# A change to a kernel

A Trainium2 kernel in raw Bass. Each change is traced through the code before it is run; then its result is given, and at the end why.

## The inputs

The reference program's inputs, by name, type and shape:

~~~text
x: float32 [32, 512, 64, 64]
L0_conv_conv1_w: float32 [128, 512]
L0_conv_bn1_g: float32 [128]
L0_conv_bn1_b: float32 [128]
L0_conv_bn1_m: float32 [128]
L0_conv_bn1_v: float32 [128]
L0_conv_q_w: float32 [64, 128]
L0_conv_bnq_g: float32 [64]
L0_conv_bnq_b: float32 [64]
L0_conv_bnq_m: float32 [64]
L0_conv_bnq_v: float32 [64]
L0_conv_k_w: float32 [16, 128]
L0_conv_v_w: float32 [32, 128]
L0_conv_bnv_g: float32 [32]
L0_conv_bnv_b: float32 [32]
L0_conv_bnv_m: float32 [32]
L0_conv_bnv_v: float32 [32]
L0_conv_emb: float32 [16, 15, 15]
L0_conv_bn2_g: float32 [128]
L0_conv_bn2_b: float32 [128]
L0_conv_bn2_m: float32 [128]
L0_conv_bn2_v: float32 [128]
L0_conv_conv3_w: float32 [512, 128]
L0_conv_bn3_g: float32 [512]
L0_conv_bn3_b: float32 [512]
L0_conv_bn3_m: float32 [512]
L0_conv_bn3_v: float32 [512]
~~~

## The kernel

This version passes the check below. Parts that the changes do not touch are left out, as marked.

~~~python
from contextlib import ExitStack
import concourse.bass as bass
from concourse.bass import OrderedEngineSet
from concourse import mybir
F32 = mybir.dt.float32
BF16 = mybir.dt.bfloat16
ALU = mybir.AluOpType
ACT = mybir.ActivationFunctionType
AX_X = mybir.AxisListType.X
P = 128
EPS = 1e-5
GROUPS = 32
R = 15
PAD = (R - 1) // 2
CHUNK = 1024
HALF = 512
NPART = 3
SPLIT = [(0, 0), (0, 1), (0, 2), (1, 0), (1, 1), (2, 0)]
NG = len(SPLIT)
BLK = 8
WROWS = 21
WCOLS = 22
TROWS = 6 * WROWS
UNITS = 6
TILE_OF = [0, 1, 2, 1, 2, 3]
HALF_OF = [0, 0, 0, 1, 1, 1]
VSLOT = [0, 1, 2, 0]
NS = 8
GUARD = 8
BY_DVE = {0: (5, 7), 1: (1, 3, 5), 2: (1, 3), 3: (3,), 4: (3,), 5: (1, 3, 5, 7)}
ACT_SLOTS = [(u, s) for u in range(UNITS) for s in range(NS) if s not in BY_DVE[u]]
DVE_SLOTS = [(u, s) for u in range(UNITS) for s in range(NS) if s in BY_DVE[u]]
STATS_AT = {1: (0, 0, 0, 0, 2, 2, 2, 2), 2: (1, 1, 1, 2, 1, 1, 2, 1), 3: (2, 2, 2, 2, 2, 2, 2, 0)}
X_AFTER = [0, 8, 14, 20]
VEC_TILES = [0, 2, 3, 6, 9, 12, 15]
POOL_TILES = [n for n in range(16) if n not in VEC_TILES]
NVEC, NPOOL = len(VEC_TILES), len(POOL_TILES)
HEAD = 1
def front_only():
    return ["gm", "gv", "c0", "nb", "c1", "q0", "k0", "c2", "q1", "k1", "c3", "q2", "k2", "q3", "k3", "cl", "cp"]
def lead_names():
    return [f"w0.{s}" for s in range(NS)] + ["r0", "r1"]
def mix_names():
    order = ["c0", "nb", "c1", "q0", "k0", "o0.0", "o0.1", "c2", "q1", "k1", "o0.2", "o0.3", "c3", "q2", "k2", "q3", "k3",
             "o1.0", "o1.1", "o1.2", "o1.3", "cl", "o2.0", "cp", "o2.1", "o2.2", "o2.3"]
    lead = lead_names()
    for t in range(4):
        order += [f"o3.{t}", lead[t]]
    return order + lead[4:]
def lam_names():
    return [f"w{u}.{s}" for u in range(1, UNITS) for s in range(NS)]
def placed(order, first=0):
    out, n = {}, first
    for name in order:
        if name[0] == "w":
            out[name] = int(name[3:]) % 2
        elif name[0] == "r":
            out[name] = int(name[1])
        elif name in ("gm", "gv"):
            out[name] = 1
        elif name.startswith("o3"):
            out[name] = 2 + int(name[3:]) % 2
        elif name == "cp":
            out[name] = out["cl"]
        else:
            out[name] = n % 4
            n += 1
    return out
def lambda_block(nc, x, w1, bn1, wq, bnq, wk, wv, bnv, emb, bn2, w3, bn3, out):
    B, C, H, W = x.shape
    N = H * W
    CT = C // P
    MID = w1.shape[0]
    QC = wq.shape[0]
    DK = wk.shape[0]
    DV = wv.shape[0]
    HEADS = QC // DK
    KV = DV + DK
    NCH = N // CHUNK
    NXB = W // BLK
    NYB = H // BLK
    XM = 10
    WPAD = W + 2 * PAD
    PT = N // P
    CPG = C // GROUPS
    KG = DK * NG
    ROW = NYB * DV
    PIX = BLK * BLK
    assert MID == P and HEADS * DV == P and DV == 32 and NCH == 4 and CT == 4 and HEADS == 4 and PIX == 64
    xv = x.rearrange("b (c p) h w -> b p c (h w)", p=P)
    ov = out.rearrange("b (c p) h w -> b p c (h w)", p=P)
    ctx = ExitStack()
    with ctx:
        def sb(name, shape, dt=F32):
            return ctx.enter_context(nc.sbuf_tensor(name, shape, dt))
        def sem(name):
            return ctx.enter_context(nc.semaphore(name))
        X = sb("X", [P, NCH, CT, CHUNK])
        region = sb("region", [P, 2 * 8192])
        Qt = sb("Qt", [P, HEADS * N], BF16)
        V = sb("V", [P, 3, NXB, ROW])
        S = sb("S", [P, HEADS, HALF])
# ... lines 103 to 111 left out
        E14 = sb("E14", [KG, 36], BF16)
        kS = sb("kS", [P, PT, DK])
        vbias = sb("vbias", [P, DV])
        st = sb("st", [P, CT, 2 * NCH, 6])
# ... lines 116 to 128 left out
        bcur = sb("bcur", [P, CT])
# ... lines 130 to 135 left out
        qD = nc.dram_tensor("q_parts", (QC, NPART, N), BF16, kind="Internal").ap()
        vD = nc.dram_tensor("v_windows", (WPAD, WROWS, ROW), F32, kind="Internal").ap()
        hD = nc.dram_tensor("lambda_sums", (2, NCH, DV, HEADS, HALF), F32, kind="Internal").ap()
        vR = nc.dram_tensor("v_rest", (WPAD, ROW), F32, kind="Internal").ap()
        Q = Qt[0:KG, :].rearrange("p (hc n b) -> p hc n b", hc=HEADS * NCH, n=PIX)
        Qg = Qt[0:KG, :].rearrange("p (h c n b) -> p h c n b", h=HEADS, c=NCH, n=PIX)
        low = Qt[96:96 + WCOLS, :].bitcast(F32)
        Vrem = low[:, 0:NXB * ROW].rearrange("p (xb r) -> p xb r", xb=NXB)
        Wrem = low[:, 2048:4096].rearrange("p (u h b n) -> p u h b n", u=2, h=HEADS, b=64)
        rep = low[0:DK, 4096:4096 + KG]
        clS = low[0:DK, 4096 + KG:4096 + KG + DV]
        Wt = region[:, :].rearrange("p (u h b n) -> p u h b n", u=2, h=HEADS, b=64)
        vS = region[:, 0:PT * DV].rearrange("p (n c) -> p n c", c=DV)
        o1 = 8192
        h1 = region[:, o1:o1 + 2048].rearrange("p (u n) -> p u n", u=2)
        T = [S[:, 0:2, :].rearrange("p h n -> p (h n)"), S[:, 2:4, :].rearrange("p h n -> p (h n)"), h1[:, 0, :], h1[:, 1, :]]
        q0 = region[0:QC, o1 + 2048:o1 + 4096].bitcast(BF16)
        q12 = region[QC:2 * QC, o1 + 2048:o1 + 6144].bitcast(BF16).rearrange("p (a n) -> p a n", a=2)
        vX = region[0:W, o1 + 4096:o1 + 4096 + BLK * XM * DV].rearrange("p (r m v) -> p r m v", r=BLK, m=XM)
        r1 = region[QC:2 * QC, o1 + 6144:o1 + 8192].rearrange("p (u n) -> p u n", u=2)
        o = 0
        w1r = region[:, o:o + C]; o += C
# ... lines 158 to 161 left out
        ident = region[:, o:o + P]; o += P
        rep0 = region[0:DK, o:o + KG].rearrange("k (a g) -> k a g", g=NG); o += KG
        six = region[0:DK, o:o + 2 * NG].rearrange("k (i g) -> k i g", g=NG); o += 2 * NG
        RR = R * R
        emb6 = region[0:KG, o:o + RR]; o += RR
# ... lines 167 to 169 left out
        ring = [ctx.enter_context(nc.psum_tensor(f"ring{i}", [P, CHUNK], F32)) for i in range(4)]
        def bank_of(k):
            return ring[2 + k // 2][:, (k % 2) * HALF:(k % 2 + 1) * HALF]
        setup_in = sem("setup_in")
        setup_mask = sem("setup_mask")
# ... lines 175 to 225 left out
        half_sum = sem("half_sum")
        half_relu = sem("half_relu")
        pool_out = sem("pool_out")
        dve_link = sem("dve_link")
# ... lines 230 to 232 left out
        out_done = [sem(f"out_done{j}") for j in range(NCH)]
        q_out = [sem(f"q_out{j}") for j in range(NCH)]
        q_in = [sem(f"q_in{j}") for j in range(NCH)]
        v_out = sem("v_out")
        v_in = [sem(f"v_in{t}") for t in range(4)]
# ... lines 238 to 240 left out
        PRO = front_only() + lead_names()
        LAM = lam_names()[:-4] + ["gm"] + lam_names()[-4:-2] + ["gv"] + lam_names()[-2:]
        LAM_END = lam_names()
        MIX = mix_names()
        END = [f"o{n // 4}.{n % 4}" for n in range(16)]
        AT_PRO = placed(PRO)
        AT_MIX = placed(MIX)
        AT_LAM = placed(LAM)
        AT_LAM_END = placed(LAM_END)
        AT_END = {name: n % 4 for n, name in enumerate(END)}
        def moved(name, im):
            if name[0] == "w":
                at = (int(name[1]), int(name[3:]))
                if at in ACT_SLOTS:
                    return [(w_by_act, im * len(ACT_SLOTS) + ACT_SLOTS.index(at) + 1)]
                return [(w_by_dve, im * len(DVE_SLOTS) + DVE_SLOTS.index(at) + 1)]
            if name == "acc2":
                return [(sum_by_act, im * 4 + 3), (sum_by_dve, im * 4 + 3)]
            if name == "acc3":
                return [(sum_by_act, im * 4 + 4), (sum_by_dve, im * 4 + 4)]
            if name[0] == "o":
                n = int(name[1]) * CT + int(name[3:])
                if n in POOL_TILES:
                    return [(half_sum, im * NPOOL + HEAD + POOL_TILES.index(n) + 1)]
                return [(out_ready, im * NVEC + HEAD + VEC_TILES.index(n) + 1)]
            if name in ("gm", "gv", "nb", "r0", "r1", "cl", "cp"):
                s = {"gm": gmean_ready, "gv": gvar_ready, "nb": nb1_ready, "r0": rem_by_act, "r1": rem_by_dve,
                     "cl": cl_ready, "cp": clp_ready}[name]
                return [(s, im + 1)]
            return [({"c": h1_ready, "q": r1_ready, "k": vs_ready}[name[0]], im * NCH + int(name[1]) + 1)]
        def prior(order, at, before):
            holds, out = dict(before), {}
            for name in order:
                out[name] = holds.get(at[name])
                holds[at[name]] = name
            return out
        LAST_LEAD = {0: "r0", 1: "r1"}
        BEFORE_PRO = prior(PRO, AT_PRO, {})
        BEFORE_LAM = prior(LAM, AT_LAM, LAST_LEAD)
        BEFORE_LAM_END = prior(LAM_END, AT_LAM_END, LAST_LEAD)
        BEFORE_MIX = prior(MIX, AT_MIX, {0: "w5.6", 1: "w5.7", 2: "acc2", 3: "acc3"})
        BEFORE_END = prior(END, AT_END, {0: "w5.6", 1: "w5.7", 2: "acc2", 3: "acc3"})
        def image_of(name, b):
            if name[0] in "oa" or (name[0] == "w" and name[1] != "0"):
                return b
            return b + 1
        def image_lam(name, b):
            return b + 1 if name in ("gm", "gv") else b
        block = ctx.enter_context(nc.Block())
        @block.sync
        def _(sp):
            def load_x(im, j):
                sp.dma_start(X[:, j, :, :], xv[im, :, :, j * CHUNK:(j + 1) * CHUNK]).then_inc(x_in[j], 16)
            def reload(b, j):
                sp.dma_start(X[:, j, :, :], xv[b, :, :, j * CHUNK:(j + 1) * CHUNK]).then_inc(res_in[j], 16)
            def store_q(im, j):
                sp.wait_ge(qparts_ready, im * NCH + j + 1)
                cols = slice(j * CHUNK, (j + 1) * CHUNK)
                sp.dma_start(qD[:, 0, cols], q0[:, cols]).then_inc(q_out[j], 16)
                sp.dma_start(qD[:, 1:NPART, cols], q12[:, :, cols]).then_inc(q_out[j], 16)
            def load_q(im, j):
                sp.wait_ge(q_out[j], im * 32 + 32)
                for g, (a, _e) in enumerate(SPLIT):
                    dst = bass.AP(Qt, g * (HEADS * N) + j * CHUNK, [[NG * HEADS * N, DK], [N, HEADS], [1, CHUNK]])
                    sp.dma_start(dst, qD[:, a, j * CHUNK:(j + 1) * CHUNK].rearrange("(h k) n -> k h n", k=DK))\
                        .then_inc(q_in[j], 16)
            def store_v(im):
                sp.wait_ge(vpad_ready, im * 3 + 3)
                sp.wait_ge(vx_ready, im * (3 * NCH) + 3 * NCH)
                for a, n in ((0, 8), (8, 8), (16, 5)):
                    sp.dma_start(vD[PAD:PAD + W, a:a + n, :],
                                 vX[:, 0:n, a // BLK:a // BLK + NYB, :].rearrange("x r m v -> x r (m v)"))\
                        .then_inc(v_out, 16)
                sp.dma_start(vR[PAD:PAD + W, :], vX[:, 5, 2:2 + NYB, :].rearrange("x m v -> x (m v)"))\
                    .then_inc(v_out, 16)
            def load_v(im):
                sp.wait_ge(v_out, im * 64 + 64)
                for t in range(3):
                    src = bass.AP(vD.tensor, t * TROWS * ROW, [[ROW, P], [BLK * WROWS * ROW, NXB], [1, ROW]])
                    sp.dma_start(V[:, t, :, :], src).then_inc(v_in[t], 16)
                sp.dma_start(Vrem, bass.AP(vR.tensor, 0, [[ROW, WCOLS], [BLK * ROW, NXB], [1, ROW]])).then_inc(vrem_in, 16)
            def load_v3(b):
                sp.wait_ge(first_done, b + 1)
                for p0, n, col in ((0, 84, 18), (84, 42, 4)):
                    src = bass.AP(vD.tensor, col * WROWS * ROW, [[ROW, n], [BLK * WROWS * ROW, NXB], [1, ROW]])
                    sp.dma_start(V[p0:p0 + n, 0, :, :], src).then_inc(v_in[3], 16)
            def shuffle(b, i):
                sp.wait_ge(sum_by_act, b * 4 + 2 * i + 2)
                sp.wait_ge(sum_by_dve, b * 4 + 2 * i + 2)
                sp.dma_start(hD[i].rearrange("c v h n -> (c v) (h n)"), S[:, :, :].rearrange("p h n -> p (h n)"))\
                    .then_inc(h_out[i], 16)
                sp.wait_ge(h_out[i], b * 16 + 16)
                for h in range(HEADS):
                    sp.dma_start(h2[h * DV:(h + 1) * DV, :, i, :], hD[i, :, :, h, :].rearrange("c v n -> v c n"))\
                        .then_inc(h_in[i], 16)
            def store_out(b, n):
                j, t = divmod(n, CT)
                if n in POOL_TILES:
                    sp.wait_ge(pool_out, b * NPOOL + HEAD + POOL_TILES.index(n) + 1)
                else:
                    sp.wait_ge(out_ready, b * NVEC + HEAD + VEC_TILES.index(n) + 1)
                sp.dma_start(ov[b, :, t, j * CHUNK:(j + 1) * CHUNK], X[:, j, t, :]).then_inc(out_done[j], 16)
            for j in range(NCH):
                sp.sem_inc(out_done[j], HEAD)
# ... lines 345 to 350 left out
            emb_at = o - 2 * 128 - 2 * RR
            for g in range(NG):
                dst = bass.AP(region, g * 16384 + emb_at, [[NG * 16384, DK], [1, RR]])
                sp.dma_start(dst, emb.rearrange("k a b -> k (a b)")).then_inc(setup_in, 16)
            sp.wait_ge(setup_pool, 1)
            for n, (bn, size) in enumerate([(bn1, MID), (bn2, P), (bnq, QC), (bnv, DV)]):
                for a in range(4):
                    sp.dma_start(par[0:size, a, n:n + 1],
# ... lines 359 to 375 left out
            for j in range(NCH):
                store_q(0, j)
                load_q(0, j)
            store_v(0)
            load_v(0)
            def lam(b, last):
                if not last:
                    for j in range(NCH):
                        sp.wait_ge(out_done[j], b * (16 * CT) + HEAD)
                        if j:
                            sp.sem_inc(x_turn, 1)
                            sp.wait_ge(w_full, b * (UNITS * NS) + NS + X_AFTER[j])
                            sp.sem_inc(x_turn, 1)
                        load_x(b + 1, j)
                        if j == 1:
                            load_v3(b)
                else:
                    load_v3(b)
                shuffle(b, 0)
                shuffle(b, 1)
            with nc.Fori(0, B - 1, engines=OrderedEngineSet([sp.engine]), hint_back_edge=True,
                         head_slot={sp.engine: 0}) as b:
                lam(b, False)
                store_q(b + 1, 0)
                load_q(b + 1, 0)
                store_out(b, 0)
                store_out(b, 1)
                store_q(b + 1, 1)
                load_q(b + 1, 1)
                store_out(b, 2)
                store_q(b + 1, 2)
                store_out(b, 3)
                store_q(b + 1, 3)
                load_q(b + 1, 2)
                load_q(b + 1, 3)
                store_v(b + 1)
                for n in range(4, 8):
                    store_out(b, n)
                load_v(b + 1)
                for n in range(8, 16):
                    store_out(b, n)
            e = B - 1
            for j in range(NCH):
                sp.wait_ge(out_done[j], e * (16 * CT) + HEAD)
                reload(e, j)
            lam(e, True)
            for n in range(16):
                store_out(e, n)
            for j in range(NCH):
                sp.wait_ge(out_done[j], B * 16 * CT + HEAD)
        N_SETUP_IN = 16 * (5 + NG + 16 + 4 * CT)
        @block.tensor
        def _(pe):
            def take(at, before, name, image, b):
                last = before[name]
                if last is not None:
                    for s, value in moved(last, image(last, b)):
                        pe.wait_ge(s, value)
                return ring[at[name]]
            def taps(u, xo, yo):
                v = int(yo == BLK - 1)
                if TILE_OF[u] == 3:
                    return E3[:, v, xo - 4, GUARD - yo:GUARD - yo + TROWS]
                e0 = GUARD + (6 * TILE_OF[u] - xo + 3) * WROWS - yo
                return Ep[:, v, e0:e0 + TROWS]
            def weights(dst, u, s):
                for i in range(4):
                    pix = 4 * s + i
                    xo, yo = 4 * HALF_OF[u] + pix // BLK, pix % BLK
                    last = nc.tensor.matmul(dst[0:TROWS, i * 256:(i + 1) * 256], taps(u, xo, yo),
                                            Q[:, :, xo * BLK + yo, :], start=(i % 2 == 0), stop=True,
                                            skip_group_check=True)
                last.then_inc(w_full, 1)
            def weights_rest(dst, half):
                for i in range(4):
                    xo = 4 * half + i
                    last = nc.tensor.matmul(dst[96:96 + WCOLS, i * 256:(i + 1) * 256], E14[:, 7 - xo:7 - xo + WCOLS],
                                            Q[:, :, xo * BLK + BLK - 1, :], start=(i % 2 == 0), stop=True,
                                            skip_group_check=True)
                last.then_inc(rem_full, 1)
            def front(name, dst, im):
                kind, j = name[0], int(name[1])
                if kind == "c":
                    for hh in range(2):
                        for c in range(CT):
                            last = nc.tensor.matmul(dst[:, hh * HALF:(hh + 1) * HALF], w1e[:, c, :],
                                                    X[:, j, c, hh * HALF:(hh + 1) * HALF],
                                                    start=(c == 0), stop=(c == CT - 1))
                    last.then_inc(c_full, 1)
                elif kind == "q":
                    pe.wait_ge(h1_ready, im * NCH + j + 1)
                    for hh in range(2):
                        last = nc.tensor.matmul(dst[0:QC, hh * HALF:(hh + 1) * HALF], wqT[:, :],
                                                h1[:, j % 2, hh * HALF:(hh + 1) * HALF], start=True, stop=True)
                    last.then_inc(q_full, 1)
                else:
                    for i in range(CHUNK // P):
                        last = nc.tensor.matmul(dst[:, i * KV:(i + 1) * KV], h1[:, j % 2, i * P:(i + 1) * P],
                                                wkvT[:, :], start=True, stop=True)
                    last.then_inc(k_full, 1)
            def small(name, dst, im):
# ... lines 477 to 480 left out
                elif name == "nb":
# ... lines 482 to 484 left out
                    last.then_inc(nb_full, 1)
                elif name == "cl":
                    for i in range(PT):
                        last = nc.tensor.matmul(dst[96:96 + DK, 0:DV], kS[:, i, :], vS[:, i, :],
                                                start=(i == 0), stop=(i == PT - 1))
                    last.then_inc(cl_full, 1)
# ... lines 491 to 493 left out
            def wait_for(name, im):
# ... lines 495 to 498 left out
                elif name == "c0":
                    pe.wait_ge(w1e_ready, im + 1)
                    for i in range(NCH):
                        pe.wait_ge(x_in[i], im * 16 + 16)
                elif name == "cl":
                    pe.wait_ge(soft_ready, im * NCH + NCH)
                elif name == "cp":
                    pe.wait_ge(cl_ready, im + 1)
                elif name == "w0.0":
                    for j in range(NCH):
                        pe.wait_ge(q_in[j], im * (16 * NG) + 16 * NG)
            def conv3(name, dst):
                j, t = int(name[1]), int(name[3:])
                for yb in range(2):
                    src = h2[:, j, :, yb * 256:(yb + 1) * 256].rearrange("p u (s n) -> p s u n", n=4)
                    last = nc.tensor.matmul(dst[:, yb * HALF:(yb + 1) * HALF], w3T[:, t, :], src, start=True, stop=True)
                last.then_inc(o_full, 1)
            def step(at, before, name, image, b):
# ... lines 517 to 523 left out
                elif name[0] == "w":
                    weights(dst, int(name[1]), int(name[3:]))
                elif name in ("r0", "r1"):
                    weights_rest(dst, int(name[1]))
                elif name in ("gm", "gv", "nb", "cl", "cp"):
                    small(name, dst, im)
                else:
                    front(name, dst, im)
            def content(half):
                for k in range(4):
                    for c in range(NCH):
                        nc.tensor.matmul(bank_of(k)[c * DV:(c + 1) * DV, :]
                                         .rearrange("p (b h n) -> p h n b", b=4, h=HEADS), CLp[:, :],
                                         Qg[:, :, c, half * 32:half * 32 + 32, 4 * k:4 * k + 4],
                                         start=True, stop=False, skip_group_check=True)
            def rest(half, i):
                for g in range(4 * i, 4 * i + 4):
                    for c in range(NCH):
                        dst = bank_of(g // 4)[c * DV:(c + 1) * DV, (g % 4) * P:(g % 4 + 1) * P]
                        yb, xb = 2 * c + g // 8, g % 8
                        nc.tensor.matmul(dst.rearrange("p (h x y) -> p h x y", h=HEADS, x=4)[:, :, :, BLK - 1],
                                         Vrem[:, xb, yb * DV:(yb + 1) * DV], Wrem[:, half, :, c * 16 + g, :],
                                         start=False, stop=False, skip_group_check=True)
            def lam(b, with_next):
                before = BEFORE_LAM if with_next else BEFORE_LAM_END
                for u in range(UNITS):
                    t = TILE_OF[u]
                    for i in range(4):
                        if u < UNITS - 1:
                            for s in (2 * i, 2 * i + 1):
                                name = f"w{u + 1}.{s}"
                                weights(take(AT_LAM, before, name, image_lam, b), u + 1, s)
                        if i == 0:
                            if u == 0:
                                pe.wait_ge(half_sum, b * NPOOL + HEAD)
                                pe.wait_ge(out_ready, b * NVEC + HEAD)
                                pe.wait_ge(clp_ready, b + 1)
                            if u == 3:
                                pe.wait_ge(sum_by_act, b * 4 + 2)
                                pe.wait_ge(sum_by_dve, b * 4 + 2)
                            if u in (0, 3):
                                content(HALF_OF[u])
                            if u == 1:
                                pe.wait_ge(vrem_in, b * 16 + 16)
                                pe.wait_ge(rem_by_act, b + 1)
                                pe.wait_ge(rem_by_dve, b + 1)
                            if u < 3:
                                pe.wait_ge(v_in[t], b * 16 + 16)
                            elif t == 3:
                                pe.wait_ge(v_in[3], b * 32 + 32)
                            pe.wait_ge(w_by_act, b * len(ACT_SLOTS) + sum(a[0] <= u for a in ACT_SLOTS))
                            pe.wait_ge(w_by_dve, b * len(DVE_SLOTS) + sum(a[0] <= u for a in DVE_SLOTS))
                        for g in range(4 * i, 4 * i + 4):
                            for c in range(NCH):
                                yb, xb = 2 * c + g // 8, g % 8
                                last = nc.tensor.matmul(bank_of(i)[c * DV:(c + 1) * DV, (g % 4) * P:(g % 4 + 1) * P],
                                                        V[0:TROWS, VSLOT[t], xb, yb * DV:(yb + 1) * DV],
                                                        Wt[0:TROWS, u % 2, :, c * 16 + g, :],
                                                        start=False, stop=(u % 3 == 2), skip_group_check=True)
                        if u % 3 == 1:
                            rest(HALF_OF[u], i)
                        if u % 3 == 2:
                            last.then_inc(sum_full, 1)
                        elif u == 0 and i == 3:
                            last.then_inc(first_done, 1)
                        if with_next and (u, i) == (UNITS - 2, 1):
                            step(AT_LAM, before, "gm", image_lam, b)
                        if with_next and (u, i) == (UNITS - 2, 2):
                            step(AT_LAM, before, "gv", image_lam, b)
# ... lines 593 to 603 left out
            def at_image(name, b):
                return b
            for name in PRO:
                step(AT_PRO, BEFORE_PRO, name, at_image, 0)
# ... lines 608 to 619 left out
        def move_weights(engine_copy, at, u, s):
            src = ring[at][0:TROWS, :].rearrange("p (n hb) -> p hb n", n=4)
            dst = Wt[0:TROWS, u % 2, :, :, 4 * s:4 * s + 4].rearrange("p h b n -> p (h b) n")
            return engine_copy(dst, src)
        def move_rest(engine_copy, at, half):
            src = ring[at][96:96 + WCOLS, :].rearrange("p (n hb) -> p hb n", n=4)
            return engine_copy(Wrem[:, half, :, :, :].rearrange("p h b n -> p (h b) n"), src)
        def move_sums(engine_copy, k):
            src = bank_of(k).rearrange("p (g h x y) -> p g h y x", g=4, h=HEADS, x=4)
            dst = S[:, :, (k // 2) * 256:(k // 2 + 1) * 256].rearrange("p h (y b x) -> p b h y x", y=BLK, x=4)
            return engine_copy(dst[:, 4 * (k % 2):4 * (k % 2) + 4, :, :, :], src)
        @block.scalar
        def _(act):
            def bn2_relu(b, j):
                if j == 0:
                    for i in range(2):
                        act.wait_ge(h_in[i], b * 64 + 64)
                part = h2[:, j, :, :].rearrange("p u n -> p (u n)")
                nc.scalar.activation(part, part, ACT.Relu, bias=pbi[:, 1:2], scale=psc[:, 1:2]).then_inc(h2_ready, 1)
            def softmax_exp(im, j):
                cols = slice(j * (CHUNK // P), (j + 1) * (CHUNK // P))
                act.wait_ge(kmax_done, im * NCH + j + 1)
                nc.scalar.activation(kS[:, cols, :], kS[:, cols, :], ACT.Exp).then_inc(kexp_done, 1)
            def spread_v(im, j):
                act.wait_ge(vs_ready, im * NCH + j + 1)
                a = 2 * j
                even = vS[0:W, :, :].rearrange("p (a i) v -> p i a v", i=4)
                odd = vS[W:2 * W, :, :].rearrange("p (a i) v -> p i a v", i=4)
                nc.scalar.copy(vX[:, 0:8:2, a + 1:a + 3, :], odd[:, :, a:a + 2, :]).then_inc(vx_ready, 1)
                nc.scalar.copy(vX[:, 1:7:2, a + 1:a + 3, :], even[:, 1:4, a:a + 2, :]).then_inc(vx_ready, 1)
                nc.scalar.copy(vX[:, 7, a:a + 2, :], even[:, 0, a:a + 2, :]).then_inc(vx_ready, 1)
            def relu_half(b, n):
                i = POOL_TILES.index(n)
                act.wait_ge(half_sum, b * NPOOL + HEAD + i + 1)
                nc.scalar.activation(T[i % 4], T[i % 4], ACT.Relu,
                                     bias=bcur[:, n % CT:n % CT + 1]).then_inc(half_relu, 1)
            def slot(at, im, u, s):
                act.wait_ge(w_full, im * (UNITS * NS) + u * NS + s + 1)
                move_weights(nc.scalar.copy, at, u, s).then_inc(w_by_act, 1)
            def sums(b, half, k):
                act.wait_ge(sum_full, b * 8 + half * 4 + k + 1)
                if k == 0:
                    if half == 0:
                        act.wait_ge(pool_out, b * NPOOL + HEAD)
                    else:
                        act.wait_ge(h_out[0], b * 16 + 16)
                move_sums(nc.scalar.copy, k).then_inc(sum_by_act, 1)
            def lam(b, with_next):
                act.wait_ge(v_out, b * 64 + 64)
                act.wait_ge(pool_out, b * NPOOL + HEAD)
                if with_next:
                    nc.scalar.activation(early[:, :], gvar[:, :], ACT.Sqrt)
                for u in range(UNITS):
                    if u < UNITS - 1:
                        for s in range(NS):
                            if (u + 1, s) in ACT_SLOTS:
                                slot(AT_LAM[f"w{u + 1}.{s}"], b, u + 1, s)
                            if u == 2 and s == 4:
                                sums(b, 0, 0)
                            if u == 2 and s == 7:
                                sums(b, 0, 2)
                            if with_next and (u, s) == (UNITS - 2, 6):
                                sqrt_of_var(b + 1)
                    else:
                        sums(b, 1, 0)
                        sums(b, 1, 2)
            def front(name, at, im, with_reload):
                kind, j = name[0], int(name[1])
                src = ring[at[name]]
                if kind == "c":
                    if j == 0:
                        act.wait_ge(nb1_ready, im + 1)
                    if j >= 2:
                        act.wait_ge(k_full, im * NCH + j - 1)
                    act.wait_ge(c_full, im * NCH + j + 1)
                    nc.scalar.activation(h1[:, j % 2, :], src[:, :], ACT.Relu, bias=nb1[:, 0:1]).then_inc(h1_ready, 1)
                    if with_reload:
                        act.dma_start(X[:, j, :, :], xv[im - 1, :, :, j * CHUNK:(j + 1) * CHUNK]).then_inc(res_in[j], 16)
                elif kind == "q":
                    act.wait_ge(q_full, im * NCH + j + 1)
                    for yb in range(2):
                        psum = src[0:QC, yb * HALF:(yb + 1) * HALF].rearrange("p (y b x) -> p x y b", y=BLK, x=BLK)
                        dst = q0[:, j * CHUNK:(j + 1) * CHUNK].rearrange("p (x y u b) -> p u x y b", x=BLK, y=BLK, u=2)
                        last = nc.scalar.activation(dst[:, yb, :, :, :], psum, ACT.Identity, bias=pbi[0:QC, 2:3])
                    last.then_inc(qh_ready, 1)
                else:
                    act.wait_ge(r1_ready, im * NCH + j + 1)
                    nc.scalar.copy(q12[:, 0, j * CHUNK:(j + 1) * CHUNK], r1[:, j % 2, :]).then_inc(qm_done, 1)
                    spread_v(im, j)
                    softmax_exp(im, j)
            def lead(name, at, im):
                if name[0] == "r":
                    if name == "r0":
                        act.wait_ge(rem_full, im * 2 + 1)
                        move_rest(nc.scalar.copy, at[name], 0).then_inc(rem_by_act, 1)
                elif (0, int(name[3:])) in ACT_SLOTS:
                    slot(at[name], im, 0, int(name[3:]))
            def keys_out(at, im):
                act.wait_ge(cl_full, im + 1)
                nc.scalar.copy(clS, ring[at["cl"]][96:96 + DK, 0:DV]).then_inc(cl_ready, 1)
            def sqrt_of_var(im):
                act.wait_ge(gvar_ready, im + 1)
                nc.scalar.activation(rstd[:, :], gvar[:, :], ACT.Sqrt).then_inc(sqrt_done, 1)
            act.wait_ge(setup_dve, 1)
            nc.scalar.activation(psc[:, :], par[:, 3, :], ACT.Sqrt).then_inc(setup_act, 1)
            sqrt_of_var(0)
            act.wait_ge(setup_vd, 8 * 16)
            for name in PRO:
                if name[0] in "wr":
                    lead(name, AT_PRO, 0)
                elif name == "cl":
                    keys_out(AT_PRO, 0)
                elif name[0] in "cqk" and name[1] in "0123":
                    front(name, AT_PRO, 0, False)
            with nc.Fori(0, B - 1, engines=OrderedEngineSet([act.engine]), hint_back_edge=True,
                         head_slot={act.engine: 0}) as b:
                lam(b, True)
                late = []
                for name in MIX:
                    if name[0] in "wr":
                        lead(name, AT_MIX, b + 1)
                    elif name == "cl":
                        keys_out(AT_MIX, b + 1)
                    elif name[0] in "cqk" and name[1] in "0123":
                        front(name, AT_MIX, b + 1, True)
                    for n in late:
                        relu_half(b, n)
                    late = []
                    if name == "c0":
                        bn2_relu(b, 0)
                        bn2_relu(b, 1)
                    if name == "k0":
                        bn2_relu(b, 2)
                        bn2_relu(b, 3)
                    if name[0] == "o" and int(name[1]) * CT + int(name[3:]) in POOL_TILES:
                        late.append(int(name[1]) * CT + int(name[3:]))
                assert not late
            lam(B - 1, False)
            for j in range(NCH):
                bn2_relu(B - 1, j)
            for n in POOL_TILES:
                relu_half(B - 1, n)
        @block.vector
        def _(dve):
            class Chain:
                def __init__(self, base):
                    self.base, self.n = base, 0
                def __call__(self, ins):
                    self.n += 1
                    ins.then_inc(dve_link, 1)
                    dve.wait_ge(dve_link, self.base + self.n)
            def newton(chain, v, r, t):
                for _ in range(2):
                    chain(nc.vector.tensor_tensor(t, r, r, ALU.mult))
                    chain(nc.vector.tensor_tensor(t, t, v, ALU.mult))
                    chain(nc.vector.tensor_scalar(t, t, -0.5, 1.5, ALU.mult, ALU.add))
                    chain(nc.vector.tensor_tensor(r, r, t, ALU.mult))
            def stats_part(im, n):
                j, hh, c = n // 8, n // 4 % 2, n % 4
                if n % 8 == 0:
                    dve.wait_ge(x_in[j], im * 16 + 16)
                return nc.vector.bn_stats(st[:, c, 2 * j + hh, :], X[:, j, c, hh * HALF:(hh + 1) * HALF])
            def gn_aggregate(chain, last, im):
                chain(last)
                nc.vector.memset(gtmp[:, :], 0.0)
                for c in range(CT):
                    done = nc.vector.bn_aggr(mv[:, c, :], st[:, c, :, :].rearrange("p a s -> p (a s)"))
                done.then_inc(stats_ready, 1)
            def gn_mean(chain, at, im):
                dve.wait_ge(gm_full, im + 1)
                nc.vector.tensor_copy(gmean[:, :], ring[at["gm"]][:, 0:CT]).then_inc(gmean_ready, 1)
                dve.wait_ge(gmean_ready, im + 1)
                chain(nc.vector.tensor_tensor(gtmp[:, :], mv[:, :, 0], gmean[:, :], ALU.subtract))
                chain(nc.vector.tensor_tensor(gtmp[:, :], gtmp[:, :], gtmp[:, :], ALU.mult))
                nc.vector.tensor_tensor(gve[:, :], gtmp[:, :], mv[:, :, 1], ALU.add).then_inc(gve_ready, 1)
            def gn_var(at, im):
                dve.wait_ge(gv_full, im + 1)
                nc.vector.tensor_scalar(gvar[:, :], ring[at["gv"]][:, 0:CT], EPS, None, ALU.add).then_inc(gvar_ready, 1)
# ... lines 798 to 806 left out
            def gn_bias(at, im):
                dve.wait_ge(nb_full, im + 1)
                nc.vector.tensor_tensor(nb1[:, :], pbi[:, 0:1], ring[at["nb"]][:, 0:1], ALU.subtract).then_inc(nb1_ready, 1)
            def keep_for_output(chain):
                chain(nc.vector.tensor_copy(rcur[:, :], rstd[:, :]))
                chain(nc.vector.tensor_scalar(r1cur[:, :], rstd[:, :], 1.0, None, ALU.add))
                chain(nc.vector.tensor_copy(bcur[:, :], bnew[:, :]))
            def slot(at, im, u, s):
                dve.wait_ge(w_full, im * (UNITS * NS) + u * NS + s + 1)
                move_weights(nc.vector.tensor_copy, at, u, s).then_inc(w_by_dve, 1)
            def sums(b, half, k):
                dve.wait_ge(sum_full, b * 8 + half * 4 + k + 1)
                if k == 1:
                    if half == 0:
                        dve.wait_ge(pool_out, b * NPOOL + HEAD)
                    else:
                        dve.wait_ge(h_out[0], b * 16 + 16)
                move_sums(nc.vector.tensor_copy, k).then_inc(sum_by_dve, 1)
            def lam(chain, b, with_next):
                n = 0
                dve.wait_ge(v_out, b * 64 + 64)
                dve.wait_ge(pool_out, b * NPOOL + HEAD)
                for u in range(UNITS):
                    if u < UNITS - 1:
                        for s in range(NS):
                            if (u + 1, s) in DVE_SLOTS:
                                slot(AT_LAM[f"w{u + 1}.{s}"], b, u + 1, s)
                            if with_next and (u, s) == (UNITS - 2, 3):
                                gn_mean(chain, AT_LAM, b + 1)
                            if with_next and (u, s) == (UNITS - 2, 5):
                                gn_var(AT_LAM, b + 1)
                            if u == 2 and s == 6:
                                sums(b, 0, 1)
                            if u == 3 and s == 0:
                                sums(b, 0, 3)
                            if with_next and u in STATS_AT:
                                for _ in range(STATS_AT[u][s]):
                                    last = stats_part(b + 1, n)
                                    n += 1
                                    if n == 8 * NCH:
                                        gn_aggregate(chain, last, b + 1)
                    else:
                        if with_next:
                            assert n == 8 * NCH
                            gn_rstd(chain, b + 1)
                        sums(b, 1, 1)
                        sums(b, 1, 3)
            def k_chunk(j):
                n = CHUNK // P
                k, m = kS[:, j * n:(j + 1) * n, :], kst[:, j * n:(j + 1) * n]
                return k, m, m.unsqueeze(2).to_broadcast([P, n, DK])
            def softmax_sum(chain, im, j):
                k, m, spread = k_chunk(j)
                dve.wait_ge(kexp_done, im * NCH + j + 1)
                chain(nc.vector.reduce_sum(m, k, AX_X))
                chain(nc.vector.reciprocal(m, m))
                nc.vector.tensor_tensor(k, k, spread, ALU.mult).then_inc(soft_ready, 1)
            def front(chain, name, at, im):
                kind, j = name[0], int(name[1])
                src = ring[at[name]]
                if kind == "q":
                    if j:
                        softmax_sum(chain, im, j - 1)
                    dve.wait_ge(q_full, im * NCH + j + 1)
                    dve.wait_ge(qh_ready, im * NCH + j + 1)
                    if j >= 2:
                        dve.wait_ge(qparts_ready, im * NCH + j - 1)
                    for yb in range(2):
                        psum = src[0:QC, yb * HALF:(yb + 1) * HALF].rearrange("p (y b x) -> p x y b", y=BLK, x=BLK)
                        hi = q0[:, j * CHUNK:(j + 1) * CHUNK].rearrange("p (x y u b) -> p u x y b", x=BLK, y=BLK, u=2)
                        low = r1[:, j % 2, :].rearrange("p (x y u b) -> p u x y b", x=BLK, y=BLK, u=2)
                        last = nc.vector.scalar_tensor_tensor(low[:, yb, :, :, :], psum, pbi[0:QC, 2:3],
                                                              hi[:, yb, :, :, :], ALU.add, ALU.subtract)
                    last.then_inc(r1_ready, 1)
                elif kind == "k":
                    dve.wait_ge(k_full, im * NCH + j + 1)
                    n = CHUNK // P
                    kv = src[:, 0:n * KV].rearrange("p (n c) -> p n c", c=KV)
                    chain(nc.vector.tensor_copy(kS[:, j * n:(j + 1) * n, :], kv[:, :, DV:KV]))
                    nc.vector.tensor_tensor(vS[:, j * n:(j + 1) * n, :], kv[:, :, 0:DV],
                                            vbias[:, :].unsqueeze(1).to_broadcast([P, n, DV]),
                                            ALU.add).then_inc(vs_ready, 1)
                    k, m, spread = k_chunk(j)
                    chain(nc.vector.reduce_max(m, k, AX_X))
                    nc.vector.tensor_tensor(k, k, spread, ALU.subtract).then_inc(kmax_done, 1)
# ... lines 892 to 900 left out
            def output(chain, name, at, b):
# ... lines 902 to 907 left out
                if n in POOL_TILES:
                    i = POOL_TILES.index(n)
                    if i >= 4:
                        dve.wait_ge(pool_out, b * NPOOL + HEAD + i - 3)
                    elif i < 2:
                        dve.wait_ge(h_out[1], b * 16 + 16)
                    nc.vector.scalar_tensor_tensor(T[i % 4], X[:, j, t, :], rcur[:, t:t + 1],
                                                   src[:, :], ALU.mult, ALU.add).then_inc(half_sum, 1)
                else:
# ... lines 917 to 920 left out
                    nc.vector.scalar_tensor_tensor(X[:, j, t, :], src[:, :], bcur[:, t:t + 1], X[:, j, t, :],
                                                   ALU.add, ALU.max).then_inc(out_ready, 1)
            def lead(name, at, im):
                if name == "w0.0":
                    dve.wait_ge(vx_ready, im * (3 * NCH) + 3 * NCH)
                if name[0] == "r":
                    if name == "r1":
                        dve.wait_ge(rem_full, im * 2 + 2)
                        move_rest(nc.vector.tensor_copy, at[name], 1).then_inc(rem_by_dve, 1)
                elif (0, int(name[3:])) in DVE_SLOTS:
                    slot(at[name], im, 0, int(name[3:]))
            def mixed(chain, order, at, b, im):
                for name in order:
                    if name[0] in "wr":
                        lead(name, at, im)
                    elif name[0] == "o":
                        output(chain, name, at, b)
                    elif name == "nb":
                        gn_bias(at, im)
                    elif name == "cp":
                        content(chain, name, at, im)
                    elif name[0] in "qk":
                        front(chain, name, at, im)
                        if name == "k3":
                            softmax_sum(chain, im, NCH - 1)
# ... lines 946 to 975 left out
            by_dx = Esel.rearrange("p (a b) -> p b a", a=R)
            for i, rows in ((0, R), (1, R - 1)):
                dst = Ep[:, i, GUARD + 3 * WROWS:GUARD + (3 + R) * WROWS].rearrange("p (b a) -> p b a", a=WROWS)
                chain(nc.vector.tensor_copy(dst[:, :, 0:rows], by_dx[:, :, 0:rows]))
            nc.vector.tensor_copy(E14[:, 7:7 + R], Esel[:, (R - 1) * R:R * R])
            for i in range(2):
                for xo in range(4, 8):
                    for n, col, length in ((0, 18, 84), (84, 4, 42)):
                        e0 = GUARD + (col - xo + 3) * WROWS
                        last = nc.vector.tensor_copy(E3[:, i, xo - 4, GUARD + n:GUARD + n + length],
                                                     Ep[:, i, e0:e0 + length])
            chain(last)
            dve.wait_ge(setup_pe, 1)
            nc.vector.tensor_copy(w1T[:, :, :].rearrange("p c n -> p (c n)"), ring[0][:, 0:HALF])
            nc.vector.tensor_copy(w3T[:, :, :].rearrange("p c n -> p (c n)"), ring[0][:, HALF:2 * HALF])
            nc.vector.tensor_copy(wqT[:, :], ring[1][:, 0:QC])
            nc.vector.tensor_copy(wkvT[:, :], ring[1][:, QC:QC + KV])
            chain(nc.vector.tensor_copy(vbias[:, :], ring[1][:, P:P + DV]))
            for n in range(8 * NCH):
                last = stats_part(0, n)
            gn_aggregate(chain, last, 0)
            gn_mean(chain, AT_PRO, 0)
            gn_var(AT_PRO, 0)
            gn_rstd(chain, 0)
            mixed(chain, PRO, AT_PRO, 0, 0)
            keep_for_output(chain)
            pre = chain.n
            LOOP_LINKS = 37
            with nc.Fori(0, B - 1, engines=OrderedEngineSet([dve.engine]), hint_back_edge=True,
                         head_slot={dve.engine: 0}) as b:
                chain = Chain(b * LOOP_LINKS + pre)
                lam(chain, b, True)
                mixed(chain, MIX, AT_MIX, b, b + 1)
                keep_for_output(chain)
                assert chain.n == LOOP_LINKS, chain.n
            chain = Chain((B - 1) * LOOP_LINKS + pre)
            lam(chain, B - 1, False)
            mixed(chain, END, AT_END, B - 1, B)
        @block.gpsimd
        def _(pool):
            nc.gpsimd.memset(par[:, :, :], 1.0).then_inc(setup_pool, 1)
            nc.gpsimd.memset(ident, 0.0).then_inc(setup_pool, 1)
            pool.wait_ge(setup_pool, 2)
            nc.gpsimd.affine_select(out=ident, in_=ident, compare_op=ALU.not_equal, fill=1.0, base=0,
                                    pattern=[[-1, P]], channel_multiplier=1).then_inc(setup_pool, 1)
            nc.gpsimd.memset(six, 0.0).then_inc(setup_gp, 1)
            n = 1
            for i in range(2):
                for gg in range(NG):
                    if SPLIT[gg][1] > i:
                        pool.wait_ge(setup_gp, n)
                        nc.gpsimd.memset(six[:, i, gg:gg + 1], -1.0).then_inc(setup_gp, 1)
                        n += 1
            pool.wait_ge(setup_gp, n)
            nc.gpsimd.memset(rep0, 0.0).then_inc(setup_pool, 1)
            pool.wait_ge(setup_pool, 4)
            nc.gpsimd.affine_select(out=rep0, in_=rep0, compare_op=ALU.not_equal, fill=1.0, base=0,
                                    pattern=[[-1, DK], [0, NG]], channel_multiplier=1).then_inc(setup_gp, 1)
            nc.gpsimd.memset(grp[:, :], 1.0 / CPG).then_inc(setup_gp, 1)
            n += 2
            gv = grp[:, :].rearrange("p (a c) -> p a c", c=CPG)
            pool.wait_ge(setup_gp, n)
            nc.gpsimd.affine_select(out=gv, in_=gv, compare_op=ALU.is_ge, fill=0.0, base=0,
                                    pattern=[[-CPG, P // CPG], [0, CPG]], channel_multiplier=1).then_inc(setup_gp, 1)
            n += 1
            pool.wait_ge(setup_gp, n)
            nc.gpsimd.affine_select(out=gv, in_=gv, compare_op=ALU.is_ge, fill=0.0, base=CPG - 1,
                                    pattern=[[CPG, P // CPG], [0, CPG]], channel_multiplier=-1).then_inc(setup_pool, 1)
            def pad_v(im, after, value):
                pool.wait_ge(after, value)
                pool.wait_ge(pool_out, im * NPOOL + HEAD)
                pool.sem_inc(vpad_turn, 1)
                nc.gpsimd.memset(vX[:, 0:7, 0, :], 0.0).then_inc(vpad_ready, 1)
                nc.gpsimd.memset(vX[:, 7, 8, :], 0.0).then_inc(vpad_ready, 1)
                nc.gpsimd.memset(vX[:, 0:6, 9, :], 0.0).then_inc(vpad_ready, 1)
            def split_q(im, j):
                cols = slice(j * CHUNK, (j + 1) * CHUNK)
                pool.wait_ge(qm_done, im * NCH + j + 1)
                nc.gpsimd.tensor_tensor(q12[:, 1, cols], r1[:, j % 2, :], q12[:, 0, cols], ALU.subtract)\
                    .then_inc(qparts_ready, 1)
            def add_x(b, n):
                j, t = divmod(n, CT)
                i = POOL_TILES.index(n)
                pool.wait_ge(half_relu, b * NPOOL + i + 1)
                nc.gpsimd.tensor_tensor(X[:, j, t, :], X[:, j, t, :], T[i % 4], ALU.add).then_inc(pool_out, 1)
            def mixed(b):
                last, outs = "v", 0
                for name in MIX:
                    if name[0] == "k":
                        if last == "v":
                            pool.wait_ge(vpad_ready, b * 3 + 6)
                        elif last == "o":
                            pool.wait_ge(pool_out, b * NPOOL + HEAD + outs)
                        split_q(b + 1, int(name[1]))
                        last = "k"
                    elif name[0] == "o" and int(name[1]) * CT + int(name[3:]) in POOL_TILES:
                        if last == "k":
                            pool.wait_ge(qparts_ready, (b + 1) * NCH + splits)
                        elif last == "v":
                            pool.wait_ge(vpad_ready, b * 3 + 6)
                        add_x(b, int(name[1]) * CT + int(name[3:]))
                        last, outs = "o", outs + 1
                    if name[0] == "k":
                        splits = int(name[1]) + 1
# ... lines 1080 to 1091 left out
_IN = ["x"] + ["L0_conv_" + n for n in (
    "conv1_w bn1_g bn1_b bn1_m bn1_v q_w bnq_g bnq_b bnq_m bnq_v k_w v_w bnv_g bnv_b bnv_m bnv_v emb "
    "bn2_g bn2_b bn2_m bn2_v conv3_w bn3_g bn3_b bn3_m bn3_v").split()]
def kernel(**inputs):
# ... lines 1096 to 1100 left out
    for name in _IN:
        a = np.ascontiguousarray(inputs[name])
        arrays[name + "_dram"] = a
        ap[name.replace("L0_conv_", "")] = nc.dram_tensor(name + "_dram", a.shape, mybir.dt.from_np(a.dtype),
                                                          kind="ExternalInput").ap()
    out = nc.dram_tensor("out_dram", inputs["x"].shape, F32, kind="ExternalOutput").ap()
# ... lines 1107 to 1109 left out
    got = run_bass_kernel_spmd(nc, [arrays], core_ids=[0])
    return got.results[0]["out_dram"]
~~~

## The check

Each version is built for the chip and then run in the instruction-level simulator with its race detector on. The run must end, and the outputs must be finite and agree with the reference within bounds. A version can fail by a data race, a semaphore race, a deadlock, NaN or inf, wrong values, a read of memory that it has not written, or a refusal by the build. The simulator fills memory that was never written with NaN and refuses most reads of bytes that still belong to an earlier tile.

## Change 1, to the kernel above

~~~diff
--- before.py
+++ after.py
@@ -27,7 +27,7 @@
 VSLOT = [0, 1, 2, 0]
 NS = 8
 GUARD = 8
-BY_DVE = {0: (5, 7), 1: (1, 3, 5), 2: (1, 3), 3: (3,), 4: (3,), 5: (1, 3, 5, 7)}
+BY_DVE = {0: (3, 5), 1: (1, 3, 5), 2: (1, 3), 3: (3,), 4: (3,), 5: (1, 3, 5, 7)}
 ACT_SLOTS = [(u, s) for u in range(UNITS) for s in range(NS) if s not in BY_DVE[u]]
 DVE_SLOTS = [(u, s) for u in range(UNITS) for s in range(NS) if s in BY_DVE[u]]
 STATS_AT = {1: (0, 0, 0, 0, 2, 2, 2, 2), 2: (1, 1, 1, 2, 1, 1, 2, 1), 3: (2, 2, 2, 2, 2, 2, 2, 0)}
@@ -39,14 +39,14 @@
 def front_only():
     return ["gm", "gv", "c0", "nb", "c1", "q0", "k0", "c2", "q1", "k1", "c3", "q2", "k2", "q3", "k3", "cl", "cp"]
 def lead_names():
-    return [f"w0.{s}" for s in range(NS)] + ["r0", "r1"]
+    return ["w0.0", "w0.1", "w0.2", "w0.3", "r0", "r1", "w0.4", "w0.5", "w0.6", "w0.7"]
 def mix_names():
     order = ["c0", "nb", "c1", "q0", "k0", "o0.0", "o0.1", "c2", "q1", "k1", "o0.2", "o0.3", "c3", "q2", "k2", "q3", "k3",
-             "o1.0", "o1.1", "o1.2", "o1.3", "cl", "o2.0", "cp", "o2.1", "o2.2", "o2.3"]
-    lead = lead_names()
+             "o1.0", "o1.1", "o1.2", "o1.3", "cl", "o2.0", "cp", "o2.1", "o2.2", "w0.0", "o2.3", "w0.1"]
+    lead = lead_names()[2:]
     for t in range(4):
-        order += [f"o3.{t}", lead[t]]
-    return order + lead[4:]
+        order += [f"o3.{t}", lead[2 * t], lead[2 * t + 1]]
+    return order
 def lam_names():
     return [f"w{u}.{s}" for u in range(1, UNITS) for s in range(NS)]
 def placed(order, first=0):
@@ -58,7 +58,7 @@
             out[name] = int(name[1])
         elif name in ("gm", "gv"):
             out[name] = 1
-        elif name.startswith("o3"):
+        elif name.startswith("o3") or name in ("o2.2", "o2.3"):
             out[name] = 2 + int(name[3:]) % 2
         elif name == "cp":
             out[name] = out["cl"]
@@ -274,7 +274,7 @@
                 out[name] = holds.get(at[name])
                 holds[at[name]] = name
             return out
-        LAST_LEAD = {0: "r0", 1: "r1"}
+        LAST_LEAD = {0: "w0.6", 1: "w0.7"}
         BEFORE_PRO = prior(PRO, AT_PRO, {})
         BEFORE_LAM = prior(LAM, AT_LAM, LAST_LEAD)
         BEFORE_LAM_END = prior(LAM_END, AT_LAM_END, LAST_LEAD)
@@ -407,12 +407,11 @@
                 store_out(b, 3)
                 store_q(b + 1, 3)
                 load_q(b + 1, 2)
-                load_q(b + 1, 3)
                 store_v(b + 1)
-                for n in range(4, 8):
+                for n in range(4, 7):
                     store_out(b, n)
                 load_v(b + 1)
-                for n in range(8, 16):
+                for n in range(7, 16):
                     store_out(b, n)
             e = B - 1
             for j in range(NCH):
@@ -714,6 +713,12 @@
                         move_rest(nc.scalar.copy, at[name], 0).then_inc(rem_by_act, 1)
                 elif (0, int(name[3:])) in ACT_SLOTS:
                     slot(at[name], im, 0, int(name[3:]))
+            def load_q(im, j):
+                act.wait_ge(q_out[j], im * 32 + 32)
+                for g, (a, _e) in enumerate(SPLIT):
+                    dst = bass.AP(Qt, g * (HEADS * N) + j * CHUNK, [[NG * HEADS * N, DK], [N, HEADS], [1, CHUNK]])
+                    act.dma_start(dst, qD[:, a, j * CHUNK:(j + 1) * CHUNK].rearrange("(h k) n -> k h n", k=DK))\
+                        .then_inc(q_in[j], 16)
             def keys_out(at, im):
                 act.wait_ge(cl_full, im + 1)
                 nc.scalar.copy(clS, ring[at["cl"]][96:96 + DK, 0:DV]).then_inc(cl_ready, 1)
@@ -740,6 +745,7 @@
                         lead(name, AT_MIX, b + 1)
                     elif name == "cl":
                         keys_out(AT_MIX, b + 1)
+                        load_q(b + 1, NCH - 1)
                     elif name[0] in "cqk" and name[1] in "0123":
                         front(name, AT_MIX, b + 1, True)
                     for n in late:
~~~

### Trace

1. Hunks in order.
 - `BY_DVE[0]` goes from (5, 7) to (3, 5). This changes who moves w0.3 and w0.7, and indices in `w_by_act` and `w_by_dve`.
 - `lead_names` puts r0, r1 between w0.3 and w0.4.
 - `mix_names` puts w0.0 after o2.2 and w0.1 after o2.3, then two leads after each o3.t.
 - `placed` sends o2.2 and o2.3 to rings 2 and 3.
 - `LAST_LEAD` becomes w0.6, w0.7.
 - SP drops `load_q(b + 1, 3)` in its loop and issues `load_v` before store 7 instead of after it.
 - ACT gains its own `load_q`, called after `keys_out` in the loop; it touches Qt, qD, `q_out[3]`, `q_in[3]`.

2. Counts for w0. ACT_SLOTS for u=0 is 0,1,2,4,6,7 and DVE_SLOTS is 3,5. Lengths stay 6 and 2, so per-image totals hold. Lists are in ascending s and the leads run in ascending s. Then `ACT_SLOTS.index(at) + 1` equals the real count: w0.6 gives 5 and w0.7 gives 6, both before w1.0. `w_full` skips r0 and r1 (they raise `rem_full`), so `u * NS + s + 1` still names the right matmul group.

3. Prologue rings. Ring 0 holds w0.0, w0.2, r0, w0.4, w0.6; ring 1 holds w0.1, w0.3, r1, w0.5, w0.7. `prior` makes r0 wait on w0.2 (ACT), w0.4 on `rem_by_act`, r1 on w0.3 (DVE), w0.5 on `rem_by_dve`. ACT reaches w0.2, r0, w0.4 in that order, and DVE reaches w0.3, r1, w0.5. No cycle forms. In lam, w1.0 on ring 0 waits for w0.6 at image b: `image_lam` returns b, giving b*len + 5, the image just led. w1.1 waits for w0.7 likewise.

4. Loop rings by hand. The counter gives c0 0, nb 1, c1 2, q0 3, k0 0, o0.0 1, o0.1 2, c2 3, q1 0, k1 1, o0.2 2, o0.3 3, c3 0, q2 1, k2 2, q3 3, k3 0, o1.0 1, o1.1 2, o1.2 3, o1.3 0, cl 1, o2.0 2, cp 1, o2.1 3. Then o2.2 on 2 (after o2.0), w0.0 on 0 (after o1.3), o2.3 on 3 (after o2.1), w0.1 on 1 (after cp). o3.0 and o3.2 use 2, o3.1 and o3.3 use 3. Each predecessor's wait names its reader: w0.0 waits on `half_sum` for tile 7, w0.1 on `clp_ready`. `image_of` gives b for o and b+1 for w0, r, cl, cp. Rings 2 and 3 are next used by `content`, behind waits for all `half_sum` and `out_ready`. The bank conflict question closes.

5. Does the earlier w0.0 overwrite live bytes in `Wt[0]`? That is region 0..8191, where vS occupies 0..1023. vS is read by PE in cl, issued before w0.0; matmuls complete in program order, as the Trainium skill's TensorE page states, so `w_full` covers it. ACT's own reads in `spread_v` precede its write, and both w0 copies lie behind waits derived from PE after cl. For DVE, `lead` at w0.0 waits `vx_ready` for all 12 copies before its first move, w0.3. T[2] and T[3] lie in h1, at 8192 and up, outside `Wt[0]`; w1 still waits `pool_out`. Previous `Wt[0]` reads by PE at u=4 precede w0.0 in PE order.

6. Does r0 or r1 moving earlier disturb Wrem? Wrem was last read by `rest` at u=4 of lam(b), before r0 in PE order, and the copy waits `rem_full`. Wrem spans low 2048..4095; rep and clS begin at 4096. Q is complete for r0 since w0.0 comes first and waits all four `q_in`. In lam, u=1 still waits `rem_by_act` and `rem_by_dve`.

7. ACT's load of Qt: are old readers done? The destination is rows 0..95, chunk 3. The last old readers are w5 and `content`, all issued before the sums. ACT waited `sum_full` at b*8 + 7 in `sums(b, 1, 2)`, and later `cl_full`, so PE had finished those reads. The source qD is written by two DMAs on `q_out[3]`; ACT waits im*32 + 32, the full count (64 at im=1). A full count means landed data, by the Trainium skill's DMA page.

8. Is anything later left unordered by taking that wait away from SP? q0 and q12 are overlaid by `Wt[1]` at w1. PE's w0.0 waits every `q_in`, and each load waited `q_out`, so the stores had read their bytes before w1 is moved. SP's next `store_q(b + 2, 3)` overwrites qD and raises `q_out[3]` again: it follows `qparts_ready` of the next image, which follows ACT's `qm_done`, after ACT's wait. The read of qD ended before `q_in[3]`, PE's w0.0 and the lam sums that SP awaits in `shuffle`. Thus neither semaphore can mix counts. For image 0 the SP load feeds `q_in[3]` to 96; image 1 from ACT takes it to 192, the value im*(16*NG) + 96. Two issuing engines are ordered through w0.0.

9. Can ACT's wait hang? It needs SP to issue `store_q(b + 1, 3)`, behind `store_out` 0..3. Tiles 0, 2, 3 come from DVE before cl. Tile 1 needs `relu_half(1)`, run after c2 is processed, and Pool's add. Pool's split of k3 needs `qm_done` from ACT's k3, also before cl. SP's `load_q` 0..2 wait only earlier stores. Tile 7's relu comes after ACT's load, but nothing SP must do before `store_q` 3 needs tile 7. So ACT proceeds.

10. Other cycles. PE stops at w0.0 for `q_in[2]`, issued by SP right after `store_q` 3, needing no later PE work. `relu_half(10)` runs after w0.0 and `relu_half(11)` after w0.1; their Ts are consumed later. DVE at tile 14 (i=8) waits `pool_out` for i=4, tile 8, whose relu runs at cp. Tile 13 (i=7) waits tile 7. `late` is empty at w0.7, so the assertion holds.

11. SP order: `load_v` now needs `v_out` from `store_v` just before, and stores 4..6 whose tiles precede cl. V and Vrem readers ended before `shuffle(b, 1)` passed. Store 7 later is harmless. LOOP_LINKS stays 37, since leads make no chain link.

12. Legality of the new DMAs: HWDGE from ACT, bf16 to bf16, contiguous 1024-element runs, dim 0 of 16. `load_q` is a nested function whose names exist in scope. Parts of `step`, `wait_for`, `output` and `content` are left out; the printed waits suffice for the edges above.

13. Forecast: no fault follows from the printed lines. The riskiest new access is ACT's write of Qt chunk 3, closed by `act.wait_ge(sum_full, b * 8 + half * 4 + k + 1)` and `act.wait_ge(cl_full, im + 1)` for old readers and by `act.wait_ge(q_out[j], im * 32 + 32)` for its source. The version is expected to pass.

Verdict before the run: it passes the check (chance of passing: 85 in 100).

### Result

The version failed with a data race.

~~~text
RaceCondition: Single-core race (core 0)
WRITE(bcur) without proper synchronization with prior op READ(bcur) which is Activation instruction #136, but this WRITE is only synchronized with Activation instructions through #135.
Prior Instruction I-3179 : ACT Activation wait:S[half_sum]>=R[Activation_tmp_3176] out=[dt.float32@region_set+9216:[[16384, 128], [1, 1024]]] in=[dt.float32@region_set+9216:[[16384, 128], [1, 1024]], dt.float32@bcur_set+1:[[4, 128], [1, 1]], 1, 0] func=ActivationFunctionType.Relu  update:S[half_relu]++1
Current Instruction I-4035 : DVE TensorCopy wait:S[dve_link]>=R[DVE_tmp_4032] out=[dt.float32@bcur_set:[[4, 128], [1, 4]]] in=[dt.float32@bnew_set:[[4, 128], [1, 4]]]  update:S[dve_link]++1
~~~

## Trying a fix

DVE's `bcur` copy in `keep_for_output` is unordered after ACT's Relu, I-3179. `region` offset 9216 is T[3] and bias column 1 gives n % 4 = 1: tile 13, i = 7. ACT runs that Relu just after `lead` for r0. Formerly DVE ended with r1, behind r0, which PE issues after ACT's w0.6; both late Relus preceded that. The new `lead_names` and `BY_DVE[0]` leave w0.5 as DVE's last lead; the ring wait behind PE's w0.4 reaches ACT only through r0. Steps 9 and 10 checked that nothing hangs there, not this buffer's reuse. Tile 14's Relu, after w0.4, is exposed too. DVE must await all nine Relus before replacing `bcur`; `half_relu` counts exactly these, without HEAD. Waiting in the loop keeps the new order; the prologue has no earlier Relu.

~~~diff
--- before.py
+++ after.py
@@ -1013,4 +1013,5 @@
                 lam(chain, b, True)
                 mixed(chain, MIX, AT_MIX, b, b + 1)
+                dve.wait_ge(half_relu, b * NPOOL + NPOOL)
                 keep_for_output(chain)
                 assert chain.n == LOOP_LINKS, chain.n
~~~

The last counted increment is tile 14's Relu, so both late reads of `bcur` precede the copy. The wait should not hang: DVE has already produced every `half_sum` and its w0 moves. The next image's Relus need later DVE sums, so their increments follow this wait. LOOP_LINKS stays 37, as no chained instruction is added. The remaining risk is another edge lost with DVE's late r1; the `pool_out` wait at the start of `lam` covers the T buffers. Chance of passing: 86 in 100.

The patched version passed the check.

The run confirms that the one missing edge was DVE's reuse of `bcur`; the patched version was not run on a chip. The wait cures the fault and keeps the whole change. It also holds the `rcur` and `r1cur` copies, which no ACT Relu reads, but DVE's next `lam` waits for all of image b's `pool_out` anyway. The prologue's `keep_for_output` needs no such wait.

## Why change 1 failed

Engines synchronise only through semaphores, as the Trainium skill's overview page states, so a buffer may be rewritten only behind a wait that reaches its last reader on the other engine. Before the change a second path also gave this order: DVE's `w0.5` followed ACT's `w0.3` on ring 1, and ACT ran `w0.3` after both late relus.

On a chip, a late relu could take the next image's bias; this was not run, and timing may often hide it.

The trace in hindsight. No step visited `bcur`. Step 4 checked each ring's previous reader, and step 10 followed relus only for deadlock and for the T buffers. Step 13 then concluded "no fault follows from the printed lines". It was assumed that edges among rings, Wt, Wrem and Qt were all that the moved leads carried.

The printed code showed otherwise. `relu_half` reads `bcur[:, n % CT:n % CT + 1]`, and `keep_for_output` overwrites `bcur` right after `mixed`, with no wait on `half_relu` printed there. Step 3 wrote down what replaced one lost link without asking what the old link had carried: "w0.3 (DVE), w0.5 on `rem_by_dve`". Asking what DVE still learned of ACT after `o3.1` would have stopped at `r0`, while the patched version waits for the relus themselves.

The ring placement in step 4 and the `pool_out` counts in step 10 hold on a recount.

To carry over. When work is moved between engines or reordered in a shared PSUM ring, list the buffers whose only order between engines came through the old ring waits, such as a per-image bias rewritten at the end of the loop body, and retrace the last semaphore that reaches the later access.
